# A change to a kernel

A Trainium2 kernel in raw Bass. Each change is traced through the code before it is run; then its result is given, and at the end why.

## The inputs

From the reference program:

~~~python
kernel_name = 'mk_prb_d1_jaxref_r4_e74d09'
~~~

The reference program's inputs, by name, type and shape:

~~~text
L0_attn_x: float32 [4, 2048, 256]
L0_attn_Wq: float32 [256, 256]
L0_attn_bq: float32 [256]
L0_attn_Wk: float32 [256, 256]
L0_attn_bk: float32 [256]
L0_attn_Wv: float32 [256, 256]
L0_attn_bv: float32 [256]
L0_attn_Wo: float32 [256, 256]
L0_attn_bo: float32 [256]
L0_ffn_k0: bool [512, 1024]
L0_ffn_k1: bool [1024, 1024]
L0_ffn_k2: bool [1024, 256]
L0_ffn_s0: float32 []
L0_ffn_s1: float32 []
L0_ffn_s2: float32 []
~~~

## The kernel

This version passes the check below. Parts that the changes do not touch are left out, as marked.

~~~python
from contextlib import ExitStack
import numpy as np
import concourse.bass as bass
from concourse import mybir
ALU = mybir.AluOpType
ACT = mybir.ActivationFunctionType
AX = mybir.AxisListType
F32 = mybir.dt.float32
F32R = mybir.dt.float32r
BF16 = mybir.dt.bfloat16
U8 = mybir.dt.uint8
I32 = mybir.dt.int32
P = 128
B, N, D, H = 4, 2048, 256, 16
DH = D // H
T = B * N
G = B * H
F = 1024
C = 512
NC = T // C
CB = N // C
TT = C // P
DT = D // P
FT = F // P
KT = N // P
PARTS = 2
AUG = 3 * DH
ROWS = AUG + PARTS
EPS = 1e-5
ADDED = 2
SCALE = 1.0 / float(np.sqrt(np.float32(D)))
SAFE = 40.0
THETA = 10000.0
HEADS = 4
PASSES = G // HEADS
STEPS = HEADS * KT
PBUF = 4
BANKS = 3
FFN_FROM = 2
PIECES = 4
SPLIT_AT = 44
SUMS = 2 * FT
FIRST, SECOND, THIRD = range(3)
PROJECT_AT = 6
BURSTS = (2, 1, 2, 2, 1) * 2
ROUNDS = [(KT * j + sum(BURSTS[:n]), BURSTS[n]) for j in range(HEADS) for n in range(len(BURSTS))]
def sums_in(layer):
    return (FT, FT, TT)[layer]
def size_of(layer):
    return (2 * DT, 2 * FT, 2 * FT)[layer]
def spread(total, weights):
    ends = [round(total * sum(weights[:n + 1]) / sum(weights)) for n in range(len(weights))]
    return [e - b for b, e in zip([0] + ends, ends)]
def visits():
    weights = [3, 3, 2] * (BURSTS.count(2) * HEADS)
    counts = [[1, 2] * (FT // 2), [6] * FT, [3] * TT]
    out, at = [], 0
    for layer in (FIRST, SECOND, THIRD):
        for phase, n in enumerate(counts[layer]):
            share = [1, 0][:n] if layer == FIRST else weights[at:at + n]
            part = 0
            for count in spread(size_of(layer), share):
                out.append([(layer, phase, part + m) for m in range(count)])
                part += count
            at += n
    assert len(out) == len(weights)
    return out
def rounds():
    left, out, ends = visits(), [], []
    for at, (first, count) in enumerate(ROUNDS):
        n = 3 if count == 2 else 0
        out.append(left[:n])
        ends.append([(layer, phase) for visit in left[:n] for layer, phase, part in visit if part == size_of(layer) - 1])
        left = left[n:]
    assert not left
    return out, ends
VISITS, ENDS = rounds()
def place(projects, layer, phase):
    if layer == FIRST:
        return phase
    return (FT + 1) * layer + phase + (TT if projects else 0)
PROJECT_PLACE = FT + 1
OUTS = (place(False, THIRD, TT) + 1, place(True, THIRD, TT) + 1)
def swap_number(layer, phase):
    return (FT - 1) * layer + phase
SWAPS = swap_number(THIRD, TT - 1)
def outs_before(i, projects):
    return OUTS[True] * i - CB * TT if projects else OUTS[False] * i
def ahead(b, r, n):
    return (b, r + n) if r + n < CB else (b + 1, r + n - CB)
def exists(last_batch, r, n):
    return not last_batch or r + n < CB
def prepare(nc, a, w, scratch):
    ctx = ExitStack()
    with ctx:
        def sb(name, shape, dt):
            return ctx.enter_context(nc.sbuf_tensor(name, shape, dt))
        def sem(name):
            return ctx.enter_context(nc.semaphore(name))
        x_chunk = sb("x_chunk", [P, 2, TT, D], F32)
        stats = sb("stats", [P, 2, TT, 6], F32)
        mean2 = sb("mean2", [P, 2, TT], F32)
        diff = sb("diff", [P, 2, TT], F32)
        var = sb("var", [P, 2, TT], F32)
        eps = sb("eps", [P, 1], F32)
        minus_one = sb("minus_one", [P, 1], F32)
        std = sb("std", [P, 2, TT], F32)
        rstd = sb("rstd", [P, 2, TT], F32)
        shift_ln = sb("shift_ln", [P, 2, TT], F32)
        xn = sb("xn", [P, 2, TT, D], F32)
        xnT = sb("xnT", [P, 2, DT, C], F32)
        cos = sb("cos", [P, N], F32)
        sin = sb("sin", [P, N], F32)
        wqk = sb("wqk", [P, 2, DT, D], F32)
        wv = sb("wv", [P, DT, D], F32)
        bqk = sb("bqk", [P, 2, DT], F32)
        ident = sb("ident", [P, P], F32)
        per_head_f = sb("per_head_f", [P, 32], F32)
        per_head = sb("per_head", [P, 32], BF16)
        qk = sb("qk", [P, 8, C], F32)
        swapped = sb("swapped", [P, 2, C], F32)
        by_cos = sb("by_cos", [P, 2, C], F32)
        turned = sb("turned", [P, 2, C], F32)
        parts = sb("parts", [P, 2, PARTS, C], F32R)
        square = sb("square", [P, 4, C], BF16)
        norms = sb("norms", [P, C], F32)
        v_sb = sb("v_sb", [P, 2, H, TT, DH], F32)
        k0 = sb("k0", [P, 2 * DT, F], U8)
        k1 = sb("k1", [P, FT, F], U8)
        k2 = sb("k2", [P, FT, D], U8)
        d0 = sb("d0", [P, DT, F], BF16)
        s_in = sb("s_in", [P, 3], F32)
        sign = sb("sign", [P, 3], F32)
        size = sb("size", [P, 3], F32)
        sign2 = sb("sign2", [P, 3], F32)
        sign_n = sb("sign_n", [P, 3], F32)
        scale01 = sb("scale01", [P, 1], F32)
        worst = sb("worst", [P, 1], F32)
        worst_row = sb("worst_row", [1, P], F32)
        prod = sb("prod", [1, P // 2], F32)
        bound2 = sb("bound2", [1, 1], F32)
        bound = sb("bound", [1, 1], F32)
        ones = sb("ones", [1, G], F32)
        fill = sb("fill", [G, N], F32R)
        zero = sb("zero", [G, N], F32R)
        bcol = sb("bcol", [G, 1], F32)
        ps_t = ctx.enter_context(nc.psum_tensor("ps_t", [P, DT, C], F32))
        ps_p = ctx.enter_context(nc.psum_tensor("ps_p", [P, 2, C], F32))
        ps_v = ctx.enter_context(nc.psum_tensor("ps_v", [P, TT, D], F32))
        ps_n = ctx.enter_context(nc.psum_tensor("ps_n", [P, 2, C], F32))
        chunk_loaded = [sem(f"chunk_loaded{u}") for u in range(2)]
        ident_loaded = sem("ident_loaded")
        weights_loaded = sem("weights_loaded")
        tables_loaded = sem("tables_loaded")
        ffn_loaded = sem("ffn_loaded")
        stat_done = sem("stat_done")
        stat_step = sem("stat_step")
        rstd_done = sem("rstd_done")
        var_ready = sem("var_ready")
        std_ready = sem("std_ready")
        ln_ready = sem("ln_ready")
        consts_ready = sem("consts_ready")
        scales_step = sem("scales_step")
        signs_ready = sem("signs_ready")
        d0_ready = sem("d0_ready")
        xn_ready = sem("xn_ready")
        xn_used = sem("xn_used")
        xnT_ready = sem("xnT_ready")
        xnT_stored = [sem(f"xnT_stored{u}") for u in range(2)]
        proj_ready = sem("proj_ready")
        qk_ready = sem("qk_ready")
        square_ready = sem("square_ready")
        v_done = sem("v_done")
        norm_done = sem("norm_done")
        v_ready = sem("v_ready")
        store_begun = sem("store_begun")
        v_stored = [sem(f"v_stored{u}") for u in range(2)]
        swap_begun = sem("swap_begun")
        swap_done = sem("swap_done")
        turn_step = sem("turn_step")
        turn_done = sem("turn_done")
        split_step = sem("split_step")
        parts_ready = sem("parts_ready")
        parts_stored = [sem(f"parts_stored{u}") for u in range(2)]
        norm_used = sem("norm_used")
        bound_step = sem("bound_step")
        worst_ready = sem("worst_ready")
        worst_turned = sem("worst_turned")
        bound2_ready = sem("bound2_ready")
        bound_ready = sem("bound_ready")
        bound_spread = sem("bound_spread")
        fill_ready = sem("fill_ready")
        fill_stored = sem("fill_stored")
        x_c = a["x"].rearrange("b (r t p) d -> b r p t d", p=P, t=TT)
        q_out = scratch["q"].rearrange("a (b m p) (r n) -> b m r p a n", b=B, p=P, n=C)
        k_out = scratch["k"].rearrange("a (b m p) (r n) -> b m r p a n", b=B, p=P, n=C)
        xnT_out = scratch["xnT"].rearrange("c (k p) n -> c p k n", p=P)
        v_out = scratch["v"].rearrange("(b h) p (r t) d -> b r p h (t d)", b=B, r=CB)
        block = ctx.enter_context(nc.Block())
        @block.sync
        def _(sp):
            sp.dma_start(ident[:], a["ident"]).then_inc(ident_loaded, 16)
            for n, name in enumerate(("Wq", "Wk")):
                sp.dma_start(wqk[:, n], a[name].rearrange("(k p) n -> p k n", p=P)).then_inc(weights_loaded, 16)
            for n, name in enumerate(("bq", "bk")):
                sp.dma_start(bqk[:, n], a[name].rearrange("(m p) -> p m", p=P), allow_slow_non_contiguous=True).then_inc(weights_loaded, 16)
            sp.dma_start(per_head_f[:], a["per_head"]).then_inc(weights_loaded, 16)
# ... lines 208 to 222 left out
            with sp.Fori(0, B) as b:
                for r in range(CB):
# ... lines 225 to 227 left out
                    for j in range(4):
# ... lines 229 to 232 left out
                        sp.wait_ge(parts_ready, 16 * b + (4 * r + j + 3))
                        sp.dma_start((q_out if j < DT else k_out)[b, j % DT, r], parts[:, j % 2].bitcast(F32)).then_inc(parts_stored[j % 2], 16)
            sp.wait_ge(fill_ready, 2)
            sp.dma_start(scratch["shift"][0], fill[:].bitcast(F32)).then_inc(fill_stored, 16)
# ... lines 237 to 242 left out
        def _(act):
            for u in range(2):
                act.dma_start(x_chunk[:, u], x_c[0, u]).then_inc(chunk_loaded[u], 16)
            def deviation(n, u):
                act.wait_ge(var_ready, n + 1)
                nc.scalar.activation(std[:, u], var[:, u], ACT.Sqrt, bias=eps[:, 0:1], scale=1.0 / D).then_inc(std_ready, 1)
            def normalise(b, r):
                u = r % 2
                act.wait_ge(ln_ready, 4 * b + (r + 1))
                act.wait_ge(xn_used, 4 * b + (r + 1))
                for t in range(TT):
                    last = nc.scalar.activation(xn[:, u, t], x_chunk[:, u, t], ACT.Identity,
                                                bias=shift_ln[:, u, t:t + 1], scale=rstd[:, u, t:t + 1])
                last.then_inc(xn_ready, 1)
            def load_x(b, r, then):
                u = r % 2
                act.wait_ge(xn_ready, 4 * b + (r + 1))
                act.dma_start(x_chunk[:, u], x_c[then[0], then[1]]).then_inc(chunk_loaded[u], 16)
            def transposed(b, r):
                u = r % 2
                act.wait_ge(xn_used, 4 * b + (r + 3))
                act.wait_ge(xnT_stored[u], 32 * b + 16 * (r // 2 + 1))
                nc.scalar.activation(xnT[:, u].rearrange("p k n -> p (k n)"), ps_t[:].rearrange("p k n -> p (k n)"),
                                     ACT.Copy).then_inc(xnT_ready, 1)
# ... lines 267 to 272 left out
            def batch(b, last_batch):
                for r in range(CB):
                    act.wait_ge(weights_loaded, 16 * 6)
                    for j in range(4):
                        if j == 1 and exists(last_batch, r, 1):
                            deviation(4 * b + (r + 1), 1 - r % 2)
                        if j == 3 and exists(last_batch, r, 1):
                            normalise(*ahead(b, r, 1))
                            if exists(last_batch, r, 3):
# ... lines 282 to 295 left out
                    if last_batch:
                        part = slice(r * FT // CB, (r + 1) * FT // CB)
                        if r < DT:
                            nc.scalar.activation(w["w0"][:, r], d0[:, r], ACT.Copy, scale=sign[:, 0:1])
# ... lines 300 to 313 left out
            def turn(b, r):
                u = r % 2
                pe.wait_ge(xn_ready, 4 * b + (r + 1))
                for t in range(TT):
                    for k in range(DT):
                        last = nc.tensor.transpose(ps_t[:, k, t * P:(t + 1) * P], xn[:, u, t, k * P:(k + 1) * P], ident[:])
                last.then_inc(xn_used, 1)
# ... lines 321 to 378 left out
        def _(dve):
            steps = [0]
            def done(ins, on=None):
                steps[0] += 1
                ins.then_inc(bound_step, 1)
                dve.wait_ge(bound_step, steps[0])
# ... lines 385 to 408 left out
            def factors(bb, rr):
                u, n = rr % 2, 4 * bb + rr
                dve.wait_ge(std_ready, n + 1)
                nc.vector.reciprocal(rstd[:, u], std[:, u]).then_inc(rstd_done, 1)
                dve.wait_ge(rstd_done, n + 1)
                nc.vector.scalar_tensor_tensor(out=shift_ln[:, u], in0=mean2[:, u], scalar=-0.5, in1=rstd[:, u],
                                               op0=ALU.mult, op1=ALU.mult).then_inc(ln_ready, 1)
# ... lines 416 to 419 left out
            def swap(b, n):
                dve.wait_ge(qk_ready, 16 * b + (n + 1))
                dve.wait_ge(turn_done, 16 * b + (n + 7))
                dve.sem_inc(swap_begun, 1)
                nc.vector.stream_shuffle(swapped[:, n % 2], qk[:, n % 8], [i ^ 1 for i in range(32)]).then_inc(swap_done, 1)
            def keep_norms(b, r):
                dve.wait_ge(norm_done, 4 * b + (r + 2))
                dve.wait_ge(norm_used, 4 * b + (r + 2))
                nc.vector.tensor_tensor(norms[:], norms[:], ps_n[:, r % 2], ALU.max).then_inc(norm_used, 1)
            def split(b, n):
                x, p = turned[:, n % 2], parts[:, n % 2]
                if n % 4 == ADDED:
                    dve.wait_ge(turn_done, 16 * b + (n + 8))
                    dve.wait_ge(turn_step, 32 * b + (2 * n + 2))
                    dve.wait_ge(parts_ready, 16 * b + (n + 1))
                    nc.vector.tensor_tensor(x, by_cos[:, n % 2], swapped[:, n % 2], ALU.add).then_inc(turn_done, 1)
                dve.wait_ge(turn_done, 16 * b + (n + 9))
                dve.wait_ge(parts_stored[n % 2], 128 * b + 16 * (n // 2 + 1))
                nc.vector.tensor_copy(p[:, 0], x).then_inc(split_step, 1)
                dve.wait_ge(split_step, 16 * b + (n + 1))
                nc.vector.tensor_tensor(p[:, 1], x, p[:, 0].bitcast(F32), ALU.subtract).then_inc(parts_ready, 1)
            def bound_scores():
                dve.wait_ge(worst_turned, 1)
                done(nc.vector.tensor_copy(worst_row[:], ps_t[0:1, 0, 0:P]))
                done(nc.vector.tensor_tensor(prod[:], worst_row[:, 0:P // 2], worst_row[:, P // 2:P], ALU.mult))
                nc.vector.tensor_reduce(bound2[:], prod[:], AX.X, ALU.max).then_inc(bound2_ready, 1)
                dve.wait_ge(bound2_ready, 1)
                nc.vector.tensor_scalar(w["loose"][:], bound2[:], (SAFE / SCALE) ** 2, 0.0, ALU.is_le, ALU.is_equal).then_inc(fill_ready, 1)
            def spread_bound():
                dve.wait_ge(bound_spread, 1)
                done(nc.vector.tensor_scalar(bcol[:], ps_t[0:G, 1, 0:1], -1.0, None, ALU.mult))
                nc.vector.tensor_scalar(fill[:], zero[:].bitcast(F32), bcol[:, 0:1], None, ALU.add).then_inc(fill_ready, 1)
            def batch(b, last_batch):
                for r in range(CB):
# ... lines 454 to 461 left out
                    if exists(last_batch, r, 2):
                        factors(*ahead(b, r, 2))
                    if not another:
                        keep_norms(b, r)
                        dve.wait_ge(norm_used, NC + 2)
                        nc.vector.tensor_reduce(worst[:], norms[:], AX.X, ALU.max).then_inc(worst_ready, 1)
                        split(b, n + 2)
                        bound_scores()
                    else:
                        split(b, n + 2)
                    if another:
# ... lines 473 to 475 left out
                    if another:
                        swap(b, n + 5)
                    else:
                        spread_bound()
            sums(0, 1)
            swap(0, 0)
            factors(0, 1)
            swap(0, 1)
            dve.wait_ge(ffn_loaded, 16 * 6)
            nc.vector.tensor_tensor(d0[:], k0[:, 0:DT], k0[:, DT:2 * DT], ALU.subtract).then_inc(d0_ready, 1)
            done(nc.vector.tensor_scalar(sign2[:], s_in[:], 0.0, 2.0, ALU.is_ge, ALU.mult))
            done(nc.vector.tensor_scalar(sign[:], sign2[:], -1.0, None, ALU.add))
            done(nc.vector.tensor_tensor(size[:], s_in[:], sign[:], ALU.mult))
            done(nc.vector.tensor_scalar(sign2[:], sign[:], 2.0, None, ALU.mult))
            done(nc.vector.tensor_scalar(scale01[:], size[:, 0:1], size[:, 1:2], 8.0, ALU.mult, ALU.mult))
            done(nc.vector.tensor_tensor(w["scale"][:], scale01[:], s_in[:, 2:3], ALU.mult))
            nc.vector.tensor_scalar(sign_n[:], sign[:], -1.0, None, ALU.mult).then_inc(signs_ready, 1)
            with dve.Fori(0, B - 1) as b:
                batch(b, False)
            batch(B - 1, True)
def maxima(nc, w, scratch):
    ctx = ExitStack()
    with ctx:
        def sb(name, shape, dt):
            return ctx.enter_context(nc.sbuf_tensor(name, shape, dt))
        def sem(name):
            return ctx.enter_context(nc.semaphore(name))
        q_rows = sb("max_q_rows", [AUG, N], F32R)
        k_rows = sb("max_k_rows", [AUG, N], F32R)
        least = sb("least", [P, KT], F32)
        parts = sb("least_parts", [P, PARTS, KT], F32R)
        ps = ctx.enter_context(nc.psum_tensor("ps_max", [P, 2, N], F32))
        rows_loaded = sem("max_rows_loaded")
        scores_ready = sem("max_scores_ready")
        scores_used = sem("max_scores_used")
        split_step = sem("max_split_step")
        shift_ready = sem("max_shift_ready")
        shift_stored = sem("max_shift_stored")
        shift_out = scratch["shift"].rearrange("a g (t p) -> g a p t", p=P)
        block = ctx.enter_context(nc.Block())
        @block.sync
        def _(sp):
            loose = sp.value_load(w["loose"][0:1, 0:1], min_val=0, max_val=1)
            with sp.If(loose > 0):
                with sp.Fori(0, G) as g:
                    sp.wait_ge(scores_ready, KT * g + KT)
                    k_head, q_head = heads_of(scratch)
                    sp.dma_start(k_rows[0:2 * DH, :].bitcast(F32), k_head[g]).then_inc(rows_loaded, 16)
                    sp.dma_start(k_rows[2 * DH:AUG, :].bitcast(F32), k_head[g, 0]).then_inc(rows_loaded, 16)
                    sp.dma_start(q_rows[0:2 * DH, :].bitcast(F32), q_head[g, 0:1].broadcast_to([2, DH, N])).then_inc(rows_loaded, 16)
                    sp.dma_start(q_rows[2 * DH:AUG, :].bitcast(F32), q_head[g, 1]).then_inc(rows_loaded, 16)
                    sp.wait_ge(shift_ready, g + 1)
                    for n in range(PARTS):
                        sp.dma_start(shift_out[g, n], parts[:, n].bitcast(F32), allow_slow_non_contiguous=True).then_inc(shift_stored, 16)
                sp.wait_ge(shift_stored, 16 * PARTS * (G + 1))
        @block.tensor
        def _(pe):
            loose = pe.value_load(w["loose"][0:1, 0:1], min_val=0, max_val=1)
            with pe.If(loose > 0):
                pe.sem_inc(scores_ready, KT)
                with pe.Fori(0, G) as g:
                    pe.wait_ge(rows_loaded, 16 * 4 * g + 16 * 4)
                    for t in range(KT):
                        pe.wait_ge(scores_used, KT * g + (t + 1))
                        for c in range(CB):
                            last = nc.tensor.matmul(ps[:, t % 2, c * C:(c + 1) * C], q_rows[:, t * P:(t + 1) * P],
                                                    k_rows[:, c * C:(c + 1) * C], start=True, stop=True)
                        last.then_inc(scores_ready, 1)
                pe.wait_ge(scores_used, KT * G + 2)
        @block.vector
        def _(dve):
            loose = dve.value_load(w["loose"][0:1, 0:1], min_val=0, max_val=1)
            with dve.If(loose > 0):
                dve.sem_inc(scores_used, 2)
                dve.sem_inc(shift_stored, 16 * PARTS)
                with dve.Fori(0, G) as g:
                    for t in range(KT):
                        dve.wait_ge(scores_ready, KT * g + (KT + t + 1))
                        nc.vector.tensor_reduce(least[:, t:t + 1], ps[:, t % 2], AX.X, ALU.max, negate=True).then_inc(scores_used, 1)
                    dve.wait_ge(scores_used, KT * g + (KT + 2))
                    dve.wait_ge(shift_stored, 16 * PARTS * g + 16 * PARTS)
                    nc.vector.tensor_copy(parts[:, 0], least[:]).then_inc(split_step, 1)
                    dve.wait_ge(split_step, g + 1)
                    nc.vector.tensor_tensor(parts[:, 1], least[:], parts[:, 0].bitcast(F32), ALU.subtract).then_inc(shift_ready, 1)
GROUP_ROWS = P // 2
LOADS = 2 * (2 + 4)
def heads_of(scratch):
    return (scratch[name].rearrange("a (g d) n -> g a d n", d=DH) for name in ("k", "q"))
def load_rows(sp, scratch, g, q_rows, k_rows, loaded):
    k_head, q_head = heads_of(scratch)
    shift = scratch["shift"].rearrange("a g (h w n) -> g w a h n", w=2, n=C)
    q_half = scratch["q"].rearrange("a (g d) (h w n) -> g a w d h n", d=DH, w=2, n=C)
    for w in range(2):
        at = GROUP_ROWS * w
        sp.dma_start(k_rows[at:at + 2 * DH, :].bitcast(F32), k_head[g]).then_inc(loaded, 16)
        sp.dma_start(k_rows[at + 2 * DH:at + AUG, :].bitcast(F32), k_head[g, 0]).then_inc(loaded, 16)
        sp.dma_start(q_rows[at:at + DH].bitcast(F32), q_half[g, 0, w]).then_inc(loaded, 16)
        sp.dma_start(q_rows[at + DH:at + 2 * DH].bitcast(F32), q_half[g, 0, w]).then_inc(loaded, 16)
        sp.dma_start(q_rows[at + 2 * DH:at + AUG].bitcast(F32), q_half[g, 1, w]).then_inc(loaded, 16)
        sp.dma_start(q_rows[at + AUG:at + ROWS].bitcast(F32), shift[g, w]).then_inc(loaded, 16)
def attend(nc, a, w, scratch, out):
    ctx = ExitStack()
    with ctx:
        def sb(name, shape, dt):
            return ctx.enter_context(nc.sbuf_tensor(name, shape, dt))
        def sem(name):
            return ctx.enter_context(nc.semaphore(name))
        k_rows = sb("k_rows", [P, 2, N], F32R)
        q_rows = sb("q_rows", [P, 2, CB // 2, C], F32R)
        v_ones = sb("v_ones", [P, 2, KT, 2 * DH], F32)
        probs = sb("probs", [P, PBUF, N], F32)
        heads = sb("heads", [P, 2, C], F32)
        sums = sb("sums", [P, 2, C], F32)
        xT = sb("xT", [P, DT, C], F32)
        xT_hi = sb("xT_hi", [P, DT, C], F32R)
        xT_lo = sb("xT_lo", [P, DT, C], F32R)
        h1_hi = sb("h1_hi", [P, FT, C], F32R)
        h1_lo = sb("h1_lo", [P, FT, C], F32R)
        h2_hi = sb("h2_hi", [P, FT, C], F32R)
        h2_lo = sb("h2_lo", [P, FT, C], F32R)
        rest = sb("rest_sum", [P, TT, D], F32)
        bo = sb("bo", [P, D], F32)
        wo = sb("wo", [P, DT, D], F32)
        bv = sb("bv", [P, DT], F32)
        headsT = sb("headsT", [P, DT, C], F32)
        y = sb("y", [P, TT, D], F32)
        carry = (xT[:, 0], headsT[:, 0])
        bv_wide = y[:, 0].rearrange("p (k n) -> p k n", k=DT)
        last_headsT = probs[:, :, 0:DT * C].rearrange("p r (k n) -> p r k n", k=DT)
        last_y = probs[:, :, DT * C:DT * C + TT * D].rearrange("p r (t d) -> p r t d", t=TT)
        ps_s = ctx.enter_context(nc.psum_tensor("ps_s", [P, 2, 2, C], F32))
        ps_o = ctx.enter_context(nc.psum_tensor("ps_o", [P, C], F32))
        ps_f = ctx.enter_context(nc.psum_tensor("ps_f", [P, BANKS, C], F32))
        rows_loaded = [sem(f"rows_loaded{u}") for u in range(2)]
        v_loaded = [sem(f"v_loaded{u}") for u in range(2)]
        consts_loaded = sem("out_consts_loaded")
        xT_loaded = sem("xT_loaded")
        x_loaded = sem("x_loaded")
        y_loaded = sem("y_loaded")
        last_loaded = [sem(f"last_loaded{r}") for r in range(CB)]
        bv_spread = sem("bv_spread")
        bias_made = sem("bias_made")
        bias_ready = sem("bias_ready")
        rows_set = sem("rows_set")
        ones_set = sem("ones_set")
        turn_begun = sem("turn_begun")
        scores_ready = sem("scores_ready")
        probs_ready = sem("probs_ready")
        pv_done = sem("pv_done")
        raw_ready = sem("raw_ready")
        tail_begun = sem("tail_begun")
        sums_spread = sem("sums_spread")
        sums_inverted = sem("sums_inverted")
        heads_ready = sem("heads_ready")
        heads_stored = [sem(f"heads_stored{u}") for u in range(2)]
        xT_high = sem("xT_high")
        xT_split = sem("xT_split")
        half_done = sem("half_done")
        group_done = sem("group_done")
        carry_added = sem("carry_added")
        high_ready = sem("high_ready")
        group_used = sem("group_used")
        rest_ready = sem("rest_ready")
        rest_stored = sem("rest_stored")
        y_stored = sem("y_stored")
        last_done = sem("last_done")
        last_ready = sem("last_ready")
        v_src = scratch["v"]
        out_rows = scratch["heads"].rearrange("(g d) n -> g d n", d=DH)
        xT_src = scratch["xnT"].rearrange("(b r) (k p) n -> b r p k n", r=CB, p=P)
        x_src = a["x"].rearrange("b (r t p) d -> b r p t d", p=P, t=TT)
        rest_out = scratch["rest"].rearrange("(b r t p) d -> b r p t d", b=B, p=P, t=TT)
        heads_src = scratch["heads"].rearrange("(b k p) (r n) -> b r p k n", b=B, p=P, n=C)
        y_out = out.rearrange("b (r t p) d -> b r p t d", p=P, t=TT)
        block = ctx.enter_context(nc.Block())
        @block.sync
        def _(sp):
            def load_head(g, u):
                load_rows(sp, scratch, g, q_rows[:, u], k_rows[:, u], rows_loaded[u])
            def load_v(g, u):
                sp.dma_start(v_ones[:, u, :, 0:DH], v_src[g]).then_inc(v_loaded[u], 16)
            def store_head(i, j):
                u = j % 2
                sp.wait_ge(heads_ready, HEADS * i + (j + 1))
                for c in range(CB):
                    sp.dma_start(out_rows[HEADS * i + j, :, c * C:(c + 1) * C], heads[32 * c:32 * c + DH, u]).then_inc(heads_stored[u], 16)
            def one_pass(b, r, last):
                i = CB * b + r
                projects = b > 0
                sp.wait_ge(rest_stored, 16 * i + 16)
                sp.sem_inc(turn_begun, 1)
                sp.dma_start(rest[:], x_src[b, r]).then_inc(x_loaded, 16)
                if projects:
                    for u in range(2):
                        sp.wait_ge(heads_stored[u], 2 * 16 * CB * CB * b + 16 * CB)
                        sp.sem_inc(turn_begun, 1)
                    sp.wait_ge(y_stored, 16 * i - 16 * (CB - 1))
                    sp.sem_inc(turn_begun, 1)
                    sp.dma_start(headsT[:], heads_src[b - 1, r]).then_inc(y_loaded, 16)
                    sp.dma_start(y[:], rest_out[b - 1, r]).then_inc(y_loaded, 16)
                for j in range(HEADS):
                    u = j % 2
                    if not last or j < 2:
                        sp.wait_ge(scores_ready, 2 * STEPS * i + 2 * KT * (j + 1))
                        load_head(HEADS * i + (j + 2), u)
                        sp.wait_ge(pv_done, STEPS * i + (KT * (j + 1) + PBUF))
                        sp.sem_inc(turn_begun, 1)
                        load_v(HEADS * i + (j + 2), u)
                    if j == 1 and not last:
                        sp.wait_ge(xT_split, i + 1)
                        sp.wait_ge(group_used, outs_before(i, projects) + place(projects, FIRST, FT) + 1 + BANKS)
                        sp.sem_inc(turn_begun, 1)
                        sp.dma_start(xT[:], xT_src[b, r + 1] if r < CB - 1 else xT_src[b + 1, 0]).then_inc(xT_loaded, 16)
                    if j == 2 and projects:
                        sp.wait_ge(group_used, outs_before(i, True) + PROJECT_PLACE + TT + BANKS)
                        sp.sem_inc(turn_begun, 1)
                        sp.dma_start(y_out[b - 1, r], y[:]).then_inc(y_stored, 16)
                    if j >= 1:
                        store_head(i, j - 1)
                sp.wait_ge(group_used, outs_before(i, projects) + OUTS[projects] + BANKS)
                sp.sem_inc(turn_begun, 1)
                sp.dma_start(rest_out[b, r], rest[:]).then_inc(rest_stored, 16)
                store_head(i, HEADS - 1)
            sp.wait_ge(rows_set, 1)
            load_head(0, 0)
            sp.dma_start(bo[:], a["bo"].rearrange("(o n) -> o n", o=1).broadcast_to([P, D])).then_inc(consts_loaded, 16)
            sp.dma_start(bv[:], a["bv"].rearrange("(k p) -> p k", p=P), allow_slow_non_contiguous=True).then_inc(consts_loaded, 16)
            sp.dma_start(wo[:], a["Wo"].rearrange("(k p) n -> p k n", p=P)).then_inc(consts_loaded, 16)
            load_v(0, 0)
            sp.dma_start(xT[:], xT_src[0, 0]).then_inc(xT_loaded, 16)
            load_head(1, 1)
            load_v(1, 1)
            sp.sem_inc(rest_stored, 16)
            sp.sem_inc(y_stored, 16)
            sp.sem_inc(heads_stored[0], 16 * CB)
            sp.sem_inc(heads_stored[1], 16 * CB)
            for b in range(B):
                for r in range(CB):
                    one_pass(b, r, b == B - 1 and r == CB - 1)
            sp.wait_ge(rest_stored, 16 * (PASSES + 1))
            for u in range(2):
                sp.wait_ge(heads_stored[u], 16 * CB * (G // 2 + 1))
            for r in range(CB):
                sp.dma_start(last_headsT[:, r], heads_src[B - 1, r]).then_inc(last_loaded[r], 16)
                sp.dma_start(last_y[:, r], rest_out[B - 1, r]).then_inc(last_loaded[r], 16)
            for r in range(CB):
                sp.wait_ge(last_ready, TT * (r + 1))
                sp.dma_start(y_out[B - 1, r], last_y[:, r]).then_inc(y_stored, 16)
            sp.wait_ge(y_stored, 16 * (NC + 1))
        @block.scalar
        def _(act):
            def exponentials(i, s):
                for half in range(2):
                    act.wait_ge(scores_ready, 2 * STEPS * i + (2 * s + half + 1))
                    if half == 0:
                        act.wait_ge(pv_done, STEPS * i + (s + 1))
                    nc.scalar.activation(probs[:, s % PBUF, half * 2 * C:(half + 1) * 2 * C],
                                         ps_s[:, half].rearrange("p c n -> p (c n)"), ACT.Exp, scale=SCALE).then_inc(probs_ready, 1)
            for i in range(PASSES):
                for s in range(STEPS):
                    exponentials(i, s)
        @block.tensor
        def _(pe):
            def scores(i, s, half):
                j, t = s // KT, s % KT
                u = j % 2
                if t == 0 and half == 0:
                    pe.wait_ge(rows_loaded[u], 16 * LOADS * 2 * i + 16 * LOADS * (j // 2 + 1))
                pe.wait_ge(probs_ready, 2 * STEPS * i + (2 * s + half + 1))
                for w in range(2):
                    rows = slice(GROUP_ROWS * w, GROUP_ROWS * w + ROWS)
                    last = nc.tensor.matmul(ps_s[:, half, w], k_rows[rows, u, t * P:(t + 1) * P],
                                            q_rows[rows, u, half], start=True, stop=True)
                last.then_inc(scores_ready, 1)
            def weigh(i, s):
                j, t = s // KT, s % KT
                u = j % 2
                if t == 0 and s == 0:
                    pe.wait_ge(ones_set, 1)
                if t == 0:
                    pe.wait_ge(v_loaded[u], 32 * i + 16 * (j // 2 + 1))
                    pe.wait_ge(raw_ready, HEADS * i + (j + 2))
                pe.wait_ge(probs_ready, 2 * STEPS * i + (2 * s + 4))
                for c in range(CB):
                    last = nc.tensor.matmul(ps_o[32 * c:32 * c + 2 * DH], v_ones[:, u, t], probs[:, s % PBUF, c * C:(c + 1) * C],
                                            start=(t == 0), stop=(t == KT - 1))
                last.then_inc(pv_done, 1)
            def out_used(i, projects, at):
                pe.wait_ge(group_used, outs_before(i, projects) + max(at + 1, BANKS))
            def beside(i, projects, layer, phase, part):
                at = place(projects, layer, phase)
                size = size_of(layer)
                if part == 0:
                    out_used(i, projects, at + 1)
                    if layer == FIRST and phase == 0:
                        pe.wait_ge(xT_split, i + 1)
                    if phase > 0:
                        pe.wait_ge(half_done, SWAPS * i + swap_number(layer, phase))
                if phase == 0 and layer > FIRST and part in (0, 2 * (FT - 2)):
                    pe.wait_ge(group_used, outs_before(i, projects) + place(projects, layer - 1, FT if part else FT - 2) + 1 + BANKS)
                k, low = part // 2, part % 2
                for half in range(2):
                    n = phase if half == 0 else (phase - 1) % sums_in(layer)
                    rows = slice(GROUP_ROWS * half, GROUP_ROWS * (half + 1))
                    bank = ps_f[:, (at + 1 - half) % BANKS]
                    if layer == FIRST:
                        to, lhs, rhs = bank, w0[rows, k, n * P:(n + 1) * P], (xT_hi, xT_lo)[low][rows, k]
                    elif layer == SECOND:
                        to, lhs, rhs = bank, w1[rows, k, n * P:(n + 1) * P], (h1_hi, h1_lo)[low][rows, k]
                    else:
                        to, lhs, rhs = bank[:, 0:D], (h2_hi, h2_lo)[low][rows, k, n * P:(n + 1) * P], w2[rows, k]
                    begins = part == 0 and (half == 0 or phase == 0)
                    ends = part == size - 1 and (half == 1 or phase == sums_in(layer) - 1)
                    last = nc.tensor.matmul(to, lhs, rhs, start=begins, stop=ends)
                    if ends:
                        last.then_inc(group_done, 1)
                    elif part == size - 1:
                        last.then_inc(half_done, 1)
            def project(i):
                pe.wait_ge(y_loaded, 32 * i - 32 * (CB - 1))
                for t in range(TT):
                    at = PROJECT_PLACE + t
                    out_used(i, True, at)
                    for k in range(DT):
                        last = nc.tensor.matmul(ps_f[:, at % BANKS, 0:D], headsT[:, k, t * P:(t + 1) * P], wo[:, k],
                                                start=(k == 0), stop=(k == DT - 1))
                    last.then_inc(group_done, 1)
            def one_pass(i, projects, last=False):
                for n, (first, count) in enumerate(ROUNDS):
                    for m in range(2 * count):
                        ahead_by = first + FFN_FROM + m // 2
                        if ahead_by < STEPS or not last:
                            scores(i, ahead_by, m % 2)
                        visit = m if count == 2 else m - 1
                        if 0 <= visit < len(VISITS[n]):
                            for layer, phase, part in VISITS[n][visit]:
                                beside(i, projects, layer, phase, part)
                    if projects and n == PROJECT_AT:
                        project(i)
                    for m in range(count):
                        weigh(i, first + m)
            w0, w1, w2 = w["w0"], w["w1"], w["w2"]
            pe.sem_inc(pv_done, PBUF)
            for s in range(FFN_FROM):
# ... lines 820 to 826 left out
            for i in range(PASSES):
                one_pass(i, i >= CB, last=i == PASSES - 1)
            pe.wait_ge(group_used, outs_before(PASSES, True) + BANKS)
            pe.wait_ge(raw_ready, G + 2)
            for r in range(CB):
                pe.wait_ge(last_loaded[r], 32)
                for t in range(TT):
                    if r > 0:
                        pe.wait_ge(last_ready, TT * (r - 1) + t + 1)
                    bank = (ps_f[:, t] if t < BANKS else ps_o)[:, 0:D]
                    for k in range(DT):
                        last = nc.tensor.matmul(bank, last_headsT[:, r, k, t * P:(t + 1) * P], wo[:, k], start=(k == 0), stop=(k == DT - 1))
# ... lines 839 to 844 left out
            def one_pass(i):
                for j in range(HEADS):
                    u = j % 2
                    if j == 0:
                        pool.wait_ge(x_loaded, 16 * i + 16)
                        for t in range(TT):
                            add = nc.gpsimd.tensor_tensor(rest[:, t], rest[:, t], bo[:], ALU.add)
                        add.then_inc(rest_ready, 1)
                    pool.wait_ge(sums_inverted, PIECES * HEADS * i + PIECES * (j + 1))
                    nc.gpsimd.tensor_tensor(heads[:, u], heads[:, u], sums[:, u], ALU.mult).then_inc(heads_ready, 1)
# ... lines 855 to 857 left out
        def _(dve):
            def finish(i, j):
                u = j % 2
                dve.wait_ge(heads_stored[u], 32 * CB * i + 16 * CB * (j // 2 + 1))
                dve.wait_ge(pv_done, STEPS * i + (KT * (j + 1) + PBUF))
                nc.vector.tensor_copy(heads[:, u], ps_o[:]).then_inc(raw_ready, 1)
                dve.wait_ge(raw_ready, HEADS * i + (j + 3))
                dve.sem_inc(tail_begun, 1)
                nc.vector.stream_shuffle(sums[:, u], heads[:, u], [DH] * 32).then_inc(sums_spread, 1)
            def invert(i, j, piece):
                at = sums[:, j % 2, piece * (C // PIECES):(piece + 1) * (C // PIECES)]
                dve.wait_ge(sums_spread, HEADS * i + (j + 1))
                nc.vector.reciprocal(at, at).then_inc(sums_inverted, 1)
            def keep(i, projects, layer):
                bank = ps_f[:, place(projects, layer, 0) % BANKS]
                dve.wait_ge(group_done, outs_before(i, projects) + place(projects, layer, 0) + 1)
                if layer == THIRD:
                    dve.wait_ge(rest_ready, i + 1)
                    add_rest(bank, TT - 1).then_inc(group_used, 1)
                else:
                    nc.vector.tensor_copy(carry[layer], bank).then_inc(group_used, 1)
            def add_rest(bank, t):
                return nc.vector.scalar_tensor_tensor(out=rest[:, t], in0=bank[:, 0:D], scalar=w["scale"][:, 0:1], in1=rest[:, t],
                                                      op0=ALU.mult, op1=ALU.add)
            def take(i, projects, layer, n):
                final = n >= sums_in(layer) - 2
                at = place(projects, layer, n + 1)
                bank = ps_f[:, at % BANKS]
                dve.wait_ge(group_done, outs_before(i, projects) + (place(projects, layer, sums_in(layer)) if final else at) + 1)
                if layer == THIRD:
                    if n == TT - 1:
                        dve.wait_ge(group_used, outs_before(i, projects) + place(projects, layer, 0) + 1 + BANKS)
                    add_rest(bank, n).then_inc(group_used, 1)
                    return
                if n == FT - 1:
                    dve.wait_ge(group_used, outs_before(i, projects) + place(projects, layer, 0) + 1 + BANKS)
                    nc.vector.tensor_tensor(carry[layer], bank, carry[layer], ALU.add).then_inc(carry_added, 1)
                    dve.wait_ge(carry_added, 2 * i + layer + 1)
                    bank = carry[layer]
                hi, lo = ((h1_hi, h1_lo), (h2_hi, h2_lo))[layer]
                hi, lo = hi[:, n], lo[:, n]
                nc.vector.tensor_scalar(hi, bank, 0.0, None, ALU.max).then_inc(high_ready, 1)
                dve.wait_ge(high_ready, SUMS * i + (FT * layer + n + 1))
                nc.vector.scalar_tensor_tensor(out=lo, in0=bank, scalar=0.0, in1=hi.bitcast(F32),
                                               op0=ALU.max, op1=ALU.subtract).then_inc(group_used, 1)
            def take_projected(i):
                dve.wait_ge(y_loaded, 32 * i - 32 * (CB - 1))
                for t in range(TT):
                    at = PROJECT_PLACE + t
                    dve.wait_ge(group_done, outs_before(i, True) + at + 1)
                    nc.vector.tensor_tensor(y[:, t], ps_f[:, at % BANKS, 0:D], y[:, t], ALU.add).then_inc(group_used, 1)
            def split(i):
                dve.wait_ge(xT_loaded, 16 * i + 16)
                nc.vector.tensor_copy(xT_hi[:], xT[:]).then_inc(xT_high, 1)
                dve.wait_ge(xT_high, i + 1)
                nc.vector.tensor_tensor(xT_lo[:], xT[:], xT_hi[:].bitcast(F32), ALU.subtract).then_inc(xT_split, 1)
            def one_pass(i, projects, last=False):
                for n, (first, count) in enumerate(ROUNDS):
                    j, ended = first // KT, first + count
                    if ended % KT == 0:
                        finish(i, j)
                    for layer, phase in ENDS[n]:
                        if phase == 0:
                            keep(i, projects, layer)
                        else:
                            take(i, projects, layer, phase - 1)
                        if phase == sums_in(layer) - 1:
                            take(i, projects, layer, phase)
                    if projects and n == PROJECT_AT:
                        take_projected(i)
                    piece = n % (len(ROUNDS) // HEADS)
                    if HEADS * i + j > 0 and piece < PIECES:
                        invert(*((i, j - 1) if j > 0 else (i - 1, HEADS - 1)), piece)
                    if first <= SPLIT_AT < ended and not last:
                        split(i + 1)
            nc.vector.memset(k_rows[:].bitcast(F32), 1.0).then_inc(rows_set, 1)
# ... lines 934 to 941 left out
            dve.wait_ge(bias_ready, 1)
            dve.sem_inc(group_used, BANKS)
            for i in range(PASSES):
                one_pass(i, i >= CB, last=i == PASSES - 1)
            for piece in range(PIECES):
                invert(PASSES - 1, HEADS - 1, piece)
            for r in range(CB):
                for t in range(TT):
                    bank = (ps_f[:, t] if t < BANKS else ps_o)[:, 0:D]
                    dve.wait_ge(last_done, TT * r + t + 1)
                    nc.vector.tensor_tensor(last_y[:, r, t], bank, last_y[:, r, t], ALU.add).then_inc(last_ready, 1)
def layer(nc, a, out):
    def dram(name, shape, dt):
        return nc.dram_tensor(name, shape, dt, kind="Internal").ap()
# ... lines 956 to 964 left out
    with ExitStack() as ctx:
        w = {
            "w0": ctx.enter_context(nc.sbuf_tensor("ffn_w0", [P, DT, F], F32R)),
            "w1": ctx.enter_context(nc.sbuf_tensor("ffn_w1", [P, FT, F], F32R)),
            "w2": ctx.enter_context(nc.sbuf_tensor("ffn_w2", [P, FT, D], F32R)),
            "scale": ctx.enter_context(nc.sbuf_tensor("ffn_scale", [P, 1], F32)),
            "loose": ctx.enter_context(nc.sbuf_tensor("loose", [1, 1], I32)),
# ... lines 972 to 975 left out
def tables():
    inv = np.float32(1.0) / np.float32(THETA) ** (np.arange(0, DH, 2, dtype=np.float32) / np.float32(DH))
    angle = np.arange(N, dtype=np.float32)[None, :] * np.repeat(inv.astype(np.float32), 2)[:, None]
    sign = np.where(np.arange(DH) % 2 == 0, np.float32(-1), np.float32(1))[:, None]
    cos = np.tile(np.cos(angle), (P // DH, 1)).astype(np.float32)
    sin = np.tile(np.sin(angle) * sign, (P // DH, 1)).astype(np.float32)
    same = (np.arange(P)[:, None] // DH == np.arange(32)[None, :] // (32 * DH // P)).astype(np.float32)
    return {"cos": cos, "sin": sin, "ident": np.eye(P, dtype=np.float32), "per_head": same}
INPUTS = {"x": "L0_attn_x", "Wq": "L0_attn_Wq", "bq": "L0_attn_bq", "Wk": "L0_attn_Wk", "bk": "L0_attn_bk", "Wv": "L0_attn_Wv",
          "bv": "L0_attn_bv", "Wo": "L0_attn_Wo", "bo": "L0_attn_bo", "k0": "L0_ffn_k0", "k1": "L0_ffn_k1", "k2": "L0_ffn_k2",
          "s0": "L0_ffn_s0", "s1": "L0_ffn_s1", "s2": "L0_ffn_s2"}
def kernel(**inputs):
# ... lines 988 to 998 left out
    for name, x in arrays.items():
        args[name[3:]] = nc.dram_tensor(name, x.shape, mybir.dt.from_np(x.dtype), kind="ExternalInput").ap()
    out = nc.dram_tensor("out_y", (B, N, D), F32, kind="ExternalOutput").ap()
    layer(nc, args, out)
    r = run_bass_kernel_spmd(nc, [arrays], core_ids=[0])
    return r.results[0]["out_y"]
~~~

## The check

Each version is built for the chip and then run in the instruction-level simulator with its race detector on. The run must end, and the outputs must be finite and agree with the reference within bounds. A version can fail by a data race, a semaphore race, a deadlock, NaN or inf, wrong values, a read of memory that it has not written, or a refusal by the build. The simulator fills memory that was never written with NaN and refuses most reads of bytes that still belong to an earlier tile.

## Change 1, to the kernel above

~~~diff
--- before.py
+++ after.py
@@ -38,11 +38,11 @@
 BANKS = 3
 FFN_FROM = 2
 PIECES = 4
-SPLIT_AT = 44
+SPLIT_AT = 57
 SUMS = 2 * FT
 FIRST, SECOND, THIRD = range(3)
-PROJECT_AT = 6
 BURSTS = (2, 1, 2, 2, 1) * 2
+PROJECT_AT = 3 * len(BURSTS) + 1
 ROUNDS = [(KT * j + sum(BURSTS[:n]), BURSTS[n]) for j in range(HEADS) for n in range(len(BURSTS))]
 def sums_in(layer):
     return (FT, FT, TT)[layer]
@@ -53,7 +53,7 @@
     return [e - b for b, e in zip([0] + ends, ends)]
 def visits():
     weights = [3, 3, 2] * (BURSTS.count(2) * HEADS)
-    counts = [[1, 2] * (FT // 2), [6] * FT, [3] * TT]
+    counts = [[1, 2] * (FT // 2), [6] * 5 + [5] * 3, [4, 4, 4, 3]]
     out, at = [], 0
     for layer in (FIRST, SECOND, THIRD):
         for phase, n in enumerate(counts[layer]):
@@ -76,10 +76,8 @@
     return out, ends
 VISITS, ENDS = rounds()
 def place(projects, layer, phase):
-    if layer == FIRST:
-        return phase
-    return (FT + 1) * layer + phase + (TT if projects else 0)
-PROJECT_PLACE = FT + 1
+    return (FT + 1) * layer + phase + (TT if projects and layer == THIRD else 0)
+PROJECT_PLACE = 2 * (FT + 1)
 OUTS = (place(False, THIRD, TT) + 1, place(True, THIRD, TT) + 1)
 def swap_number(layer, phase):
     return (FT - 1) * layer + phase
@@ -599,7 +597,7 @@
         bv = sb("bv", [P, DT], F32)
         headsT = sb("headsT", [P, DT, C], F32)
         y = sb("y", [P, TT, D], F32)
-        carry = (xT[:, 0], headsT[:, 0])
+        carry = (xT[:, 0], xT[:, 1])
         bv_wide = y[:, 0].rearrange("p (k n) -> p k n", k=DT)
         last_headsT = probs[:, :, 0:DT * C].rearrange("p r (k n) -> p r k n", k=DT)
         last_y = probs[:, :, DT * C:DT * C + TT * D].rearrange("p r (t d) -> p r t d", t=TT)
@@ -681,17 +679,17 @@
                         sp.wait_ge(pv_done, STEPS * i + (KT * (j + 1) + PBUF))
                         sp.sem_inc(turn_begun, 1)
                         load_v(HEADS * i + (j + 2), u)
-                    if j == 1 and not last:
+                    if j >= 1:
+                        store_head(i, j - 1)
+                    if j == 2 and not last:
                         sp.wait_ge(xT_split, i + 1)
-                        sp.wait_ge(group_used, outs_before(i, projects) + place(projects, FIRST, FT) + 1 + BANKS)
+                        sp.wait_ge(group_used, outs_before(i, projects) + place(projects, SECOND, FT) + 1 + BANKS)
                         sp.sem_inc(turn_begun, 1)
                         sp.dma_start(xT[:], xT_src[b, r + 1] if r < CB - 1 else xT_src[b + 1, 0]).then_inc(xT_loaded, 16)
                     if j == 2 and projects:
                         sp.wait_ge(group_used, outs_before(i, True) + PROJECT_PLACE + TT + BANKS)
                         sp.sem_inc(turn_begun, 1)
                         sp.dma_start(y_out[b - 1, r], y[:]).then_inc(y_stored, 16)
-                    if j >= 1:
-                        store_head(i, j - 1)
                 sp.wait_ge(group_used, outs_before(i, projects) + OUTS[projects] + BANKS)
                 sp.sem_inc(turn_begun, 1)
                 sp.dma_start(rest_out[b, r], rest[:]).then_inc(rest_stored, 16)
~~~

### Trace

1. The diff, in order.
 - `SPLIT_AT` 44 → 57: when the vector queue runs `split(i + 1)` (xT, xT_hi, xT_lo).
 - `PROJECT_AT` 6 → 3*10+1 = 31, defined after `BURSTS`.
 - `counts`: SECOND `[6]*5+[5]*3`, THIRD `[4,4,4,3]`.
 - `place` and `PROJECT_PLACE`: numbering of the outputs in the three ps_f banks, counted by group_done and group_used.
 - `carry[1]`: headsT[:, 0] → xT[:, 1].
 - Sync queue: `store_head(i, j - 1)` moves ahead of the xT load; that load moves from j == 1 to j == 2 and waits for the end of SECOND.

2. Schedule totals. KT is 16 and BURSTS sums to 16, so there are 40 rounds, six of every ten with count 2: 24*3 = 72 visits. New counts: FIRST 12, SECOND 30+15 = 45, THIRD 15, total 72. `assert len(out) == len(weights)` and `assert not left` both hold. `spread` ends at `round(total)`, so no part is lost.

3. Does the project step fall between SECOND and THIRD, as the places now claim? FIRST fills four count-2 rounds (n = 0, 2, 3, 5). SECOND fills 15 more, making 19: 18 in heads 0 to 2, the 19th being n = 30. THIRD starts at n = 32 and ends at n = 38. Round 31 has count 1 and no visits, and `project(i)` sits there on TensorE and `take_projected(i)` on the vector queue. Issue order is thus FIRST 0..8, SECOND 9..17, project 18..21, THIRD 22..26 when projecting, and THIRD 18..22 otherwise. OUTS stays 23 and 27. `outs_before(4, True)` = 108-16 = 92 = 4*23. The final wait is 27*16-16+3 = 419, against 92+12*27+3 = 419.

4. Bank reuse in ps_f. group_used starts at 3. `out_used` for place p waits for p+1, so places up to p-3 are evacuated.
 - SECOND phase 0 writes places 10 and 9 (banks 1 and 0); it waits for 11, so 0..7 are used, covering 7 and 6.
 - Project t=0 is place 18, bank 0; it waits for 19, so 15 is used. t=1 needs 16, t=2 needs 17, t=3 needs 18.
 - THIRD phase 0 writes places 23 and 22 (banks 2 and 1); it waits for 24, so 0..20 are used, covering 20 and 19. Phase 1, place 24 in bank 0, waits for 25, so 21 is used.
 - Pass change: bank numbering restarts at 0 after 23 outputs, but `max(at + 1, BANKS)` asks for everything of the earlier pass.
 
 Evacuation goes in place order: keep (9), takes 10..17, projected 18..21, then keep 22. The final takes wait for both final group_done increments, so the order of halves in the last phase does not matter. No bank is shared without a wait.

5. Are h1 and h2 ready? SECOND phase 0 part 0 waits for place(FIRST, 6)+4 = 10, so places 0..6, hence h1 n = 0..5; parts 0..11 use k = 0..5. Part 12 waits for 12, all nine. THIRD's waits are 15+4 = 19 and 17+4 = 21 with the new SECOND places, giving h2 n = 0..5 and then all. half_done uses `swap_number`, and the phases still give 7, 7 and 3 increments. Closed.

6. The new carry: can `keep` on SECOND write xT[:, 1] while something else needs it? The reader of the loaded xT is `split(i)`, which increments xT_split on completion. TensorE's FIRST phase 0 waits `xT_split, i + 1`, and keep waits on the resulting group_done, so both split instructions have finished. TensorE reads xT_hi and xT_lo, not xT. The two carries are separate slices. In `take` with n = 7, the add into carry waits on keep's group_used, and the following read waits on carry_added (2i+2 for SECOND).

7. The next xT load overwrites both carries. It waits `place(projects, SECOND, FT) + 1 + BANKS` = 21, so place 17 is used; that increment sits on the last instruction that reads carry[1] (`out=lo, in0=bank`). carry[0]'s last read was place 8. xT_split ≥ i+1 covers the old split. The load is ordered.

8. When does the new split run? Head 3 steps begin at 48, 50, 51, 53, 55, 56; 57 lies in n = 35. `split(i + 1)` waits xT_loaded 16(i+1)+16. It overwrites xT_hi and xT_lo, whose readers (FIRST of pass i) were covered by group_done waits in round 5. The next pass reads them after xT_split ≥ i+2. Closed for data; the wait itself may deadlock.

9. Deadlock: what must the sync queue pass before issuing that load? At j = 2: scores_ready 128i+96; pv_done 64i+52 (weighs through step 47, round 29); `store_head(i, 1)`, which needs heads_ready 4i+2, after head 1 is inverted in rounds 20..23; then group_used 21, reached by the vector queue in round 30. All precede round 35. `finish(i, 2)` in round 29 needs heads_stored[0] ≥ 128i+128, the store of head 0. That store is now at j = 1, ahead of the xT wait. Had it stayed behind a load that waits for round 30, `finish` would block; the moved lines avoid this. `finish(i, 3)` in round 39 needs store_head(i, 1), also ahead of it. The load of rows 4i+4 is before the xT wait, so TensorE's look-ahead at the end of the pass gets its rows; 4i+5 follows at j = 3.

10. The y store at j = 2 waits 18+4+3 = 25, met in round 31. `project(i)` needs y_loaded 32i-96, whose loads are issued at pass start: i = 4 gives 32, i = 15 gives 384 = 12*32. Its out_used waits need takes of round 30 and, for t = 3, take_projected t = 0; the vector queue holds no wait on later TensorE work before those. Round 31 is not a head's end, so no `finish` blocks it. Head-end rounds (n = 9, 19, 29, 39) have count 1 and no visits, so a finish waiting for pv_done never holds back evacuations needed in its own round.

11. headsT and y live longer. The pass i loads wait y_stored ≥ 16i-48 (16 at i = 4, 32 at i = 5). From i = 5 on, the store behind each awaited increment waited until every projected output was used, hence after TensorE read headsT. Nothing else printed writes headsT now. y_stored ends at 1+12+4 = 17 units, as `16 * (NC + 1)` asks. In the last pass the xT load is skipped with the split.

12. Semaphore mixing: the Trainium skill warns that two DMAs in flight on one semaphore can fill each other's count. xT_loaded has one DMA outstanding, since each load waits for the prior split. The stores of successive heads on heads_stored[u] are separated by `finish`, which waits for the full earlier count. Closed.

13. Lines 820-826, 839-844, 855-857 and 934-941 of attend are left out; the setup may use y or ps_f, but those lines are unchanged and not judged. No space grows.

14. The riskiest new access is the next xT load over both carries, closed by the wait for place(SECOND, FT)+1+BANKS; the riskiest wait is split at round 35, closed by the store_head calls placed ahead of the load. No fault was found, so the version is expected to pass.

Verdict before the run: it passes the check (chance of passing: 91 in 100).

### Result

The version passed the check. It also gave the right result on a Trainium2 chip.

## Why change 1 passed

A near version deadlocked:

~~~text
DeadlockException: Deadlock detected!
simulate(): machine quiescent with 18 timeline(s) still parked — deadlock:
  core 0 I-14757: parked on SemWait { wait: SyncWait { sync_type: semaphore, id: 187, ant_name: Some("group_used"), wait_mode: sem_ge_imm, wait_value: Some(116), wait_reg: None }, receive_overhead_ns: 12 }
  core 0 I-2665: parked on SemWait { wait: SyncWait { sync_type: semaphore, id: 187, ant_name: Some("group_used"), wait_mode: sem_ge_imm, wait_value: Some(117), wait_reg: None }, receive_overhead_ns: 0 }
[cut]
~~~

From that version to this one:

~~~diff
--- before.py
+++ after.py
@@ -39,9 +39,9 @@
 FFN_FROM = 2
 PIECES = 4
-SPLIT_AT = 59
+SPLIT_AT = 57
 SUMS = 2 * FT
 FIRST, SECOND, THIRD = range(3)
 BURSTS = (2, 1, 2, 2, 1) * 2
-PROJECT_AT = 3 * len(BURSTS) + 4
+PROJECT_AT = 3 * len(BURSTS) + 1
 ROUNDS = [(KT * j + sum(BURSTS[:n]), BURSTS[n]) for j in range(HEADS) for n in range(len(BURSTS))]
 def sums_in(layer):
@@ -54,5 +54,5 @@
 def visits():
     weights = [3, 3, 2] * (BURSTS.count(2) * HEADS)
-    counts = [[1, 2] * (FT // 2), [6] * FT, [3] * TT]
+    counts = [[1, 2] * (FT // 2), [6] * 5 + [5] * 3, [4, 4, 4, 3]]
     out, at = [], 0
     for layer in (FIRST, SECOND, THIRD):
~~~

The easiest break was the order of issue against the numbering. The rule is in the code: `out_used` waits for a running count, so outputs must be issued in `place` order. `PROJECT_PLACE = 2 * (FT + 1)` gives the projection 18..21, and `place` gives THIRD 22..26 in a projecting pass. `PROJECT_AT = 3 * len(BURSTS) + 1` is round 31. With `[6] * 5 + [5] * 3`, SECOND ends in round 30 and THIRD starts in round 32, so the numbering holds.

In the near version `[6] * FT` is 48 visits, or 16 rounds, ending in round 32. THIRD phase 0 fills round 33, and `project(i)` comes after it, in round 34. In pass 4 `outs_before` is 92. THIRD phase 0 calls `out_used` for place 23 and waits for 92 + 24 = 116. Only places 0..17 can be used by then, so `group_used` stops at 92 + 3 + 18 = 113, while the missing projection sits behind that wait on the same queue.

The message shows 116. It also shows 117 = 92 + 18 + 4 + 3, the y store's wait. The message names no engines, so TensorE for I-14757 and sync for I-2665 are likely. Passes 0 to 3 have no projection and the numbering there has no gap.

The trace in hindsight. Step 3 decided it: it counted rounds and placed the projection between SECOND and THIRD. Step 4 then followed the waits, including the 24 behind the near version's 116.

Steps 9 and 14 leave unclear which moved line counts. Step 9 says of head 0's store "the moved lines avoid this", and step 14 "closed by the store_head calls placed ahead of the load". Head 0 is stored at j == 1 in either order, ahead of a load at j == 2. Head 1's store is needed first by `finish(i, 3)` in round 39, while the load waits for round 30. So moving the load out of j == 1 is enough, and the new place of `store_head` is not needed for it.

Step 8 left the deadlock open; step 9 closed it, and the result bears that out. Step 13 left the setup lines unjudged.

To carry over. When work is moved between rounds on an in-order queue whose bank waits use a running count, list the outputs in issue order for each kind of pass. Check that the list matches the place numbers, above all at the first pass that has the extra step.
